# A change to a kernel

A Trainium2 kernel in raw Bass. Each change is traced through the code before it is run; then its result is given, and at the end why.

## The inputs

The reference program's inputs, by name, type and shape:

~~~text
L0_attn_x: float32 [32, 256, 128]
L0_attn_w_qkv: float32 [384, 128]
L0_attn_b_qkv: float32 [384]
L0_attn_w1_write: float32 [64, 128]
L0_attn_w2_write: float32 [64, 128]
L0_attn_w1_read: float32 [64, 128]
L0_attn_w2_read: float32 [64, 128]
L0_attn_w_out: float32 [128, 128]
L0_attn_b_out: float32 [128]
L0_attn_decay_logits: float32 [16]
L0_attn_bias_scale: float32 [16]
L0_ffn_Wg: float32 [128, 8]
L0_ffn_W1: float32 [8, 128, 256]
L0_ffn_W2: float32 [8, 128, 256]
L0_ffn_W3: float32 [8, 256, 128]
L0_c: float32 [32, 128]
L0_wmod: float32 [128, 768]
~~~

## The kernel

This version passes the check below. Parts that the changes do not touch are left out, as marked.

~~~python
import concourse.bass as bass
from concourse import mybir
from contextlib import ExitStack
fp32 = mybir.dt.float32
f32r = mybir.dt.float32r
bf16 = mybir.dt.bfloat16
i32 = mybir.dt.int32
u32 = mybir.dt.uint32
ALU = mybir.AluOpType
ACT = mybir.ActivationFunctionType
AX = mybir.AxisListType
P = 128
NB, T, D = 32, 256, 128
H, DH, PD = 16, 8, 4
NT = T // P
E, HF = 8, 256
NS, NM, NR = 6, 14, 6
# ... lines 18 to 26 left out
RAW0 = NS * NM
TOP = NS * NV
SCALE = float(DH) ** -0.5
# ... lines 30 to 33 left out
        self.sem, self.per = sem, per
def wait(eng, signal, batch, k=None):
# ... lines 36 to 52 left out
GROUPS = [(0, 2), (2, 10), (10, 26), (26, NB)]
# ... lines 54 to 58 left out
def live(batch):
    return not isinstance(batch, int) or 0 <= batch < NB
# ... lines 61 to 70 left out
def iterations(engine, body):
    for b in range(-4, NB + 4):
# ... lines 73 to 75 left out
def build(nc, x, w_qkv, b_qkv, w1_write, w2_write, w1_read, w2_read, w_out, b_out,
          decay_logits, bias_scale, Wg, W1, W2, W3, c, wmod, out):
    with ExitStack() as whole:
        def sb(stack, name, shape, dt=fp32):
            return stack.enter_context(nc.sbuf_tensor(name, shape, dt))
        held = []
        def sem(name):
            held.append(nc.alloc_semaphore(name=name))
            return held[-1]
# ... lines 85 to 92 left out
        x_all = sb(whole, "x_all", [P, NB * NT * D])
# ... lines 94 to 101 left out
        w_lo = sb(whole, "w_lo", [P, E, 2 * HF], f32r)
        w3 = sb(whole, "w3", [P, E, 2, D])
        expert_i = sb(whole, "expert_i", [1, TILES + RING], i32)
        row_i = sb(whole, "row_i", [1, TILES], i32)
        xg = nc.dram_tensor("xg", (XROWS, ROW), fp32).ap()
        yab = nc.dram_tensor("yab", (YROWS, D), fp32).ap()
        kq_rows = [nc.dram_tensor(f"kq_rows{n}", (2, TOP, H, T), bf16).ap() for n in range(2)]
        mod_rows = nc.dram_tensor("mod_rows", (NB, D), fp32).ap()
        mod = sb(whole, "mod", [P, 6, NB])
        ident = sb(whole, "ident", [P, P])
        mod_stored, zeros_stored, w_loaded = sem("mod_stored"), sem("zeros_stored"), sem("w_loaded")
# ... lines 113 to 116 left out
        bias_kq = a("bias_kq", [P, 2])
        gate_bias = a("gate_bias", [P, NB])
# ... lines 119 to 121 left out
        decay = a("decay", [P, H, P])
        line_decay = a("line_decay", [6 * H, 2, P])
# ... lines 124 to 127 left out
        ids = a("ids", [P, NB, NT, 2], i32)
        modr = a("modr", [NB, D])
# ... lines 130 to 140 left out
def setup(nc, stack, sem, sb, v):
    x, mod, ident = v["x"], v["mod"], v["ident"]
    w_proj, decay = v["w_proj"], v["decay"]
    with stack:
# ... lines 145 to 148 left out
        c_raw = s("c_raw", [NB, D])
        wmod_sb = s("wmod_sb", [P, 6 * D])
        bout = s("bout", [P, 1]); bias_qkv = s("bias_qkv", [P, 3 * D]); bias_v = s("bias_v", [P, 1]); bias_out = s("bias_out", [P, 1])
        bscale = s("bscale", [P, H]); zero_rows = s("zero_rows", [P, P], bf16)
        bias_turned = s("bias_turned", [P, 2, D]); log_rep = s("log_rep", [P, 6, H])
        logit = s("logit", [P, H])
        az = s("az", [P, H]); ez = s("ez", [P, H]); lz = s("lz", [P, H]); lam = s("lam", [P, H]); lam2 = s("lam2", [P, H])
        silu_c = s("silu_c", [P, NB])
        dist_i = s("dist_i", [P, P], i32); dist = s("dist", [P, P])
        steps_i = s("steps_i", [P, 2, P], i32); line_log = s("line_log", [6 * H, 1])
        e_i = s("e_i", [P, E], i32); eb_i = s("eb_i", [P, E], i32); ec_i = s("ec_i", [P, E], i32); no_i = s("no_i", [1, TILES], i32)
        tri0 = s("tri0", [P, P]); tri1 = s("tri1", [P, P])
        mask0 = s("mask0", [P, P]); mask1 = s("mask1", [P, P])
        ga_abs = s("ga_abs", [P, 2, NB]); ga_sign = s("ga_sign", [P, 2, NB]); ga_two = s("ga_two", [P, 2, NB])
        tA = stack.enter_context(nc.psum_tensor("tA", [P, 512], fp32))
        tB = stack.enter_context(nc.psum_tensor("tB", [P, 512], fp32))
        tC = stack.enter_context(nc.psum_tensor("tC", [P, 512], fp32))
        tD = stack.enter_context(nc.psum_tensor("tD", [P, 512], fp32))
        ld_w, ld_c, ld_v, ld_x, ld_d = (sem(n) for n in ("ld_w", "ld_c", "ld_v", "ld_x", "ld_d"))
# ... lines 168 to 174 stand in the diff
            @block.sync
            def _(sp):
                sp.dma_start(wq_raw[:], v["w_qkv"].rearrange("(m p) d -> p m d", p=P)).then_inc(ld_w, 16)
                for n, w in enumerate(("w1_write", "w1_read", "w2_write", "w2_read")):
                    sp.dma_start(wl_raw[:, n, :], v[w]).then_inc(ld_w, 16)
                sp.dma_start(wo_raw[:], v["w_out"]).then_inc(ld_w, 16)
# ... lines 181 to 190 stand in the diff
                n = [0]
                def step(ins):
                    ins.then_inc(pool_step, 1)
                    n[0] += 1
                    pool.wait_ge(pool_step, n[0])
                step(nc.gpsimd.memset(ident[:], 0.0))
                nc.gpsimd.affine_select(out=ident[:], in_=ident[:], compare_op=ALU.not_equal, fill=1.0, base=0,
                                        pattern=[[-1, P]], channel_multiplier=1).then_inc(ident_ok, 1)
                step(nc.gpsimd.iota(dist_i[:], pattern=[[1, P]], base=0, channel_multiplier=-1))
                nc.gpsimd.tensor_scalar(dist[:], dist_i[:], 0.0, None, ALU.max)
                step(nc.gpsimd.iota(steps_i[:, 0, :], pattern=[[-1, P]], base=P, channel_multiplier=0))
                step(nc.gpsimd.iota(steps_i[:, 1, :], pattern=[[1, P]], base=0, channel_multiplier=0))
                nc.gpsimd.tensor_copy(v["line_decay"][:], steps_i[0:6 * H]).then_inc(cols_ok, 1)
                step(nc.gpsimd.iota(e_i[:], pattern=[[1, E]], base=0, channel_multiplier=0))
# ... lines 205 to 208 left out
                nc.gpsimd.iota(v["ids"][:], pattern=[[NT, NB], [1, NT], [NB * T, 2]], base=0, channel_multiplier=NB * NT)
                nc.gpsimd.iota(eb_i[:], pattern=[[CAP, E]], base=0, channel_multiplier=0)
                nc.gpsimd.iota(no_i[:], pattern=[[1, TILES]], base=0, channel_multiplier=0)
                nc.gpsimd.memset(tri0[:], 1.0)
                step(nc.gpsimd.iota(ec_i[:], pattern=[[CAP, E]], base=0, channel_multiplier=1))
# ... lines 214 to 216 left out
                step(nc.gpsimd.affine_select(out=tri1[:], in_=tri0[:], compare_op=ALU.is_gt, fill=0.0, base=0,
                                             pattern=[[1, P]], channel_multiplier=-1))
                nc.gpsimd.tensor_copy(v["trib"][:], tri1[:])
                step(nc.gpsimd.memset(v["pads"][:], 0.0))
                step(nc.gpsimd.iota(v["pads"][:, :, D:D + 1].bitcast(i32), pattern=[[P, 16], [0, 1]], base=2 * NB * T,
                                    channel_multiplier=1))
                step(nc.gpsimd.memset(mask0[:], 0.0))
                step(nc.gpsimd.affine_select(out=mask1[:], in_=mask0[:], compare_op=ALU.is_ge, fill=MASK, base=0,
                                             pattern=[[-1, P]], channel_multiplier=1))
# ... lines 226 to 247 stand in the diff
                pe.wait_ge(ld_c, 16 * 2)
                nc.tensor.transpose(tC[:, 256:256 + NB], c_raw[:], ident[0:NB, 0:NB]).then_inc(cT_ok, 1)
                pe.wait_ge(ld_w, 16 * 6)
                for m in range(3):
                    nc.tensor.transpose(tA[:, m * P:(m + 1) * P], wq_raw[:, m, :], ident[:])
                nc.tensor.transpose(tA[:, 3 * P:4 * P], wo_raw[:], ident[:])
# ... lines 254 to 274 stand in the diff
                act.dma_start(wmod_sb[:], v["wmod"]).then_inc(ld_c, 16)
                act.dma_start(logit[:], v["decay_logits"].rearrange("(a n) -> a n", a=1).broadcast_to([P, H])).then_inc(ld_d, 16)
                act.dma_start(bscale[:], v["bias_scale"].rearrange("(a n) -> a n", a=1).broadcast_to([P, H])).then_inc(ld_v, 16)
                act.dma_start(bias_qkv[:], v["b_qkv"].rearrange("(a n) -> a n", a=1).broadcast_to([P, 3 * D])).then_inc(ld_v, 16)
                act.dma_start(bout[:], v["b_out"].rearrange("(p a) -> p a", a=1)).then_inc(ld_v, 16)
                act.dma_start(v["wg_sb"][:], v["Wg"]).then_inc(ld_v, 16)
                act.wait_ge(cT_ok, 1)
                nc.scalar.activation(silu_c[:], tC[:, 256:256 + NB], ACT.Silu).then_inc(silu_ok, 1)
                act.wait_ge(az_ok, 1)
# ... lines 284 to 298 stand in the diff
                def step(ins):
                    ins.then_inc(dve_step, 1)
                    n[0] += 1
                    dve.wait_ge(dve_step, n[0])
                for par in range(2):
                    nc.vector.memset(v["QF"][par].rearrange("p h t -> p (h t)").bitcast(u32), 0)
                dve.wait_ge(ld_d, 16)
                step(nc.vector.tensor_scalar(lam2[:], logit[:], -1.0, None, ALU.mult))
# ... lines 307 to 309 left out
                by_dim = lambda t: t.rearrange("p (h d) -> p d h", d=DH)
                nc.vector.tensor_copy(w_proj[:, 0:P].rearrange("p (d h) -> p d h", d=DH), by_dim(tA[:, P:2 * P]))
                nc.vector.tensor_scalar(w_proj[:, P:2 * P].rearrange("p (d h) -> p d h", d=DH), by_dim(tA[:, 0:P]), SCALE, None, ALU.mult)
                nc.vector.tensor_copy(w_proj[:, 2 * P:3 * P], tA[:, 2 * P:3 * P])
                nc.vector.tensor_copy(v["w_outT"][:], tA[:, 3 * P:4 * P])
                for n4 in range(4):
                    nc.vector.tensor_copy(w_proj[:, 384 + 64 * n4:448 + 64 * n4].rearrange("p (i h) -> p i h", i=PD),
                                          tB[:, 64 * n4:64 * n4 + 64].rearrange("p (h i) -> p i h", i=PD))
                dve.wait_ge(ld_v, 64)
                nc.vector.memset(v["line_scale"][:, 0:NT, :], 1.0)
                nc.vector.tensor_copy(v["line_scale"][:, NT:2 * NT, :], bscale[:].unsqueeze(1).broadcast_to([P, NT, H]))
                dve.wait_ge(ln_ok, 1)
                step(nc.vector.scalar_tensor_tensor(out=lam[:], in0=lam2[:], scalar=0.0, in1=lz[:], op0=ALU.max, op1=ALU.add))
                step(nc.vector.tensor_scalar(ez[:], lam[:], -1.0, None, ALU.mult))
# ... lines 324 to 340 stand in the diff
                    nc.vector.tensor_scalar(mod[:, m, :], mod[:, m, :], 1.0, None, ALU.add)
                gates = mod[:, 2:6:3, :]
                nc.vector.tensor_scalar(ga_sign[:], gates, 0.0, 2.0, ALU.is_ge, ALU.mult)
                step(nc.vector.tensor_scalar(ga_two[:], gates, -1.0, None, ALU.mult))
                step(nc.vector.tensor_tensor(ga_abs[:], ga_two[:], gates, ALU.max))
# ... lines 346 to 351 stand in the diff
    x_all, mod, ident = v["x_all"], v["mod"], v["ident"]
    run, onesb, trib, xg, kq_rows = v["run"], v["onesb"], v["trib"], v["xg"], v["kq_rows"]
    w_proj, w_outT, bias_kq, decay = v["w_proj"], v["w_outT"], v["bias_kq"], v["decay"]
    causal, identb = v["causal"], v["identb"]
    KT2 = 2 * NT
    with stack.enter_context(ExitStack()):
        a = lambda name, shape, dt=fp32: sb(stack, name, shape, dt)
# ... lines 359 to 362 left out
        line_part = a("line_part", [6 * H, 3, 3 * T], bf16)
# ... lines 364 to 376 left out
        st1 = a("st1", [P, 2, NT, 6]); mv1 = a("mv1", [P, NB, NT, 2])
        nm1, nb1, ve1, rs1 = (a(n, [P, NB, NT]) for n in ("nm1", "nb1", "ve1", "rs1"))
# ... lines 379 to 411 left out
        is_past = by_tile(decay)
# ... lines 413 to 415 left out
        w_hi, w_lo, expert_i, row_i, pads = v["w_hi"], v["w_lo"], v["expert_i"], v["row_i"], v["pads"]
# ... lines 417 to 427 left out
        line_decayed, line_high, line_rested, line_mid, line_low = (
            signal(n) for n in ("line_decayed", "line_high", "line_rested", "line_mid", "line_low"))
# ... lines 430 to 432 left out
        peak_step, peaked = signal("peak_step", 4), signal("peaked", 2)
        peak_split = signal("peak_split", 4)
        peak_loaded = [signal(f"peak_loaded{n}", 16) for n in range(2)]
        inc_ready, weighed = signal("inc_ready", 8), signal("weighed", 8)
        sc_ready, added, exped, pv_ready = (signal(n, 8) for n in ("sc_ready", "added", "exped", "pv_ready"))
        head_out = signal("head_out", 2)
        recip = signal("recip", 2)
# ... lines 440 to 445 stand in the diff
            sem(n) for n in ("counted", "table_step", "pads_known", "padded", "w_high"))
        flat = cross[:].rearrange("p k x -> p (k x)")
        triple = 3 * H
        cross_first = flat[:, 0:16 * triple].rearrange("p (k x) -> p k x", k=2)[:, :, 0:6 * triple] \
            .rearrange("p k (t x) -> p k t x", t=NT)[:, :, :, 0:triple].rearrange("p k t (r h) -> p k t r h", h=H)
        cross_last = flat[:, triple:13 * triple].rearrange("p (k x) -> p k x", k=2) \
# ... lines 452 to 462 left out
        with nc.Block() as block:
            @block.sync
            def _(sp):
                def hold(signal, batch, k=None):
                    wait(sp, signal, batch, k)
                    settle(sp, sp_settled)
                def slots(par, kq, rows):
                    if rows == "raw":
                        return kq_rows[par][kq, RAW0:TOP].rearrange("(s r) h t -> (r h) s t", s=NS)
                    main = kq_rows[par][kq, 0:RAW0].rearrange("(s r) h t -> r h s t", s=NS)
                    main = main[0:DH] if rows == "dims" else main[DH:NM]
                    return main.rearrange("r h s t -> (r h) s t")
                def spread(dst, parts, kq, done):
                    for s0, count, part in COMP_K if kq == 0 else COMP_Q:
                        src = parts[:, part:part + 1].broadcast_to([parts.shape[0], count, parts.shape[2]]) if kq == 0 else parts[:, 0:count]
                        sp.dma_start(dst[:, s0:s0 + count], src).then_inc(done, 16)
                def store_dims(jb, par):
                    hold(dim_low, jb)
                    for kq in range(2):
                        spread(slots(par, kq, "dims"), dim_part[:, :, kq], kq, dims_stored.sem)
                def store_lines(jb, par):
                    hold(line_low, jb)
                    for kq in range(2):
                        half = slice(kq * P, kq * P + P)
                        spread(slots(par, kq, "raw"), line_part[:, :, kq * T:(kq + 1) * T], kq, lines_stored.sem)
                        spread(slots(par, kq, "decayed")[:, :, half], line_part[:, :, 2 * T + kq * P:2 * T + (kq + 1) * P], kq, lines_stored.sem)
                def load_rows(jb, par, half):
# ... lines 490 to 494 left out
                    for quarter in (2 * half, 2 * half + 1):
                        heads = slice(4 * quarter, 4 * quarter + 4)
                        done = rows_loaded[quarter].sem
                        sp.dma_start(KT[par][0:TOP, heads, :], kq_rows[par][0, :, heads, :]).then_inc(done, 16)
                        sp.dma_start(QF[par][0:RAW0, heads, :], kq_rows[par][1, 0:RAW0, heads, :]).then_inc(done, 16)
                        sp.dma_start(QI[par][RAW0:TOP, heads, :], kq_rows[par][1, RAW0:TOP, heads, :]).then_inc(done, 16)
                def load_peaks(jb, par, half):
                    hold(used[f"max{half}"], jb)
                    sp.dma_start(QF[par][TOP:TOP + 3, 8 * half:8 * half + 8, :], peakT[half][:]).then_inc(peak_loaded[half].sem, 16)
                def body(b, par):
                    if live(b):
                        load_peaks(b, par, 1)
                    if live(b + 1):
                        load_rows(b + 1, 1 - par, 1)
                    if live(b + 2):
                        store_lines(b + 2, par)
                    if live(b + 1):
                        load_peaks(b + 1, 1 - par, 0)
                    if live(b + 2):
# ... lines 514 to 519 stand in the diff
                iterations(sp, body)
                sp.dma_start(xg[E * CAP:XROWS, :].rearrange("(n p) d -> p n d", p=P), pads[:, 8:16, :]).then_inc(padded, 16)
                sp.wait_ge(pads_known, 1)
                pad(sp, mybir.EngineType.SP, range(0, 4))
                sp.wait_ge(padded, 16 * (E + 1))
            @block.tensor
            def _(pe):
# ... lines 527 to 535 left out
                def scores(b, par, p):
# ... lines 537 to 539 left out
                    for n in range(2):
# ... lines 541 to 543 left out
                        last = nc.tensor.matmul(diagonal(sc, n), causal[:], identb[:].unsqueeze(1).broadcast_to([P, 2, P]),
                                                start=False, stop=True)
                    last.then_inc(sc_ready.sem, 1)
                def prescores(b, par, p):
# ... lines 548 to 550 left out
                    for n in range(2):
# ... lines 552 to 554 left out
                        last = nc.tensor.matmul(diagonal(pre, n), identb[:], causal[:].unsqueeze(1).broadcast_to([P, 2, P]),
# ... lines 556 to 571 left out
                def job(n, b, par):
# ... lines 573 to 579 left out
                    if name == "norm":
                        wait(pe, normed, jb)
                        for t in range(NT):
                            last = nc.tensor.transpose(B[:, t * P:(t + 1) * P], xhat[:, t, :], ident[:])
                    elif name == "kq":
# ... lines 585 to 596 left out
                    elif name == "lineT":
                        wait(pe, line_turn, jb)
                        for k in range(KT2):
                            last = nc.tensor.transpose(B[0:6 * H, k * P:(k + 1) * P], line_tok[:, k].rearrange("p c h -> p (c h)"),
                                                       ident[:])
# ... lines 602 to 612 left out
                    elif name[:-1] == "head":
                        wait(pe, head_out, jb, int(name[-1]) + 1)
                        for t in range(NT):
                            for quad in range(2):
                                last = nc.tensor.transpose(B[:, (2 * t + quad) * P:(2 * t + quad + 1) * P],
                                                           headT[:, quad * T + t * P:quad * T + (t + 1) * P], ident[:])
                    elif name == "attnT":
                        wait(pe, used["head1"], jb)
                        for t in range(NT):
                            last = nc.tensor.transpose(B[:, t * P:(t + 1) * P], attn[:, t, :], ident[:])
# ... lines 623 to 625 left out
                    elif name == "res":
                        wait(pe, used["out"], jb)
                        settle(pe, pe_settled)
                        for t in range(NT):
                            blk = slice(t * P, (t + 1) * P)
                            nc.tensor.matmul(B[:, blk], ident[:], x_all[:, span(jb * T + t * P, P)], start=True, stop=False)
                            last = nc.tensor.matmul(B[:, blk], yT[:, blk], ident[:], start=False, stop=True)
                    elif name == "norm2":
                        wait(pe, normed2, jb)
                        for t in range(NT):
                            last = nc.tensor.transpose(B[:, t * P:(t + 1) * P], xhat2[:, t, :], ident[:])
                    elif name == "back":
                        wait(pe, used["norm2"], jb)
                        for t in range(NT):
                            last = nc.tensor.transpose(B[:, t * P:(t + 1) * P], h2T[:, t * P:(t + 1) * P], ident[:])
                    elif name == "rank":
# ... lines 642 to 646 left out
                        nc.tensor.matmul(B[:, 0:NT * E].rearrange("p (t e) -> p t e", t=NT), ident[:],
                                         v["ebase"][:].unsqueeze(1).broadcast_to([P, NT, E]), start=False, stop=False)
                        last = nc.tensor.matmul(B[:, 0:NT * E].rearrange("p (t e) -> p t e", t=NT), onesb[:],
                                                run[:].unsqueeze(1).broadcast_to([P, NT, E]), start=False, stop=True)
# ... lines 651 to 678 left out
                def jobs(b, par, p, place):
                    for n, (slot, where, _, _, _) in enumerate(JOBS):
# ... lines 681 to 684 left out
                wait(pe, run_added, NB - 1)
                wait(pe, maxed, NB - 1)
                nc.tensor.matmul(pre[:, 0, 0:E], onesb[:], run[:], start=True, stop=True).then_inc(counted, 1)
            @block.vector
            def _(dve):
                def body(b, par):
                    for p in range(8):
                        if p == 0 and live(b) and not live(b - 1):
                            weigh(b, 0)
                        if live(b):
# ... lines 695 to 697 left out
                            nc.vector.tensor_tensor(diag, diag, tt[p % 2][:], ALU.add).then_inc(added.sem, 1)
# ... lines 699 to 716 left out
                        if b == NB + 1:
                            weights_rest(p)
                def weights_rest(e):
                    dve.wait_ge(w_high, e + 1)
                    nc.vector.tensor_tensor(w_lo[:, e, :], w_lo[:, e, :].bitcast(fp32), w_hi[:, e, :].bitcast(fp32), ALU.subtract)
                def bank_copies(b, p):
                    if p == 3 and live(b - 3):
                        jb = b - 3
                        wait(dve, ready["rank"], jb)
                        wait(dve, slots_ready, jb - 1)
                        B = bank[BANK["rank"]]
                        nc.vector.tensor_tensor(
# ... lines 729 to 734 stand in the diff
                        tt[p % 2][:], inc[:], decay[:, 2 * p:2 * p + 2, :].unsqueeze(2).broadcast_to([P, 2, NT, P]),
                        ALU.mult).then_inc(weighed.sem, 1)
                def first_stats(batches):
                    for jb in batches:
                        wait(dve, var, jb - 2)
                        for t in range(NT):
# ... lines 741 to 746 left out
                def extras(b, par, p):
                    if p == 0 and live(b - 3):
                        jb = b - 3
                        wait(dve, route_step, jb, 2)
                        nc.vector.tensor_tensor(
                            hot[:], v["iota8"][:].unsqueeze(1).unsqueeze(1).broadcast_to([P, NT, 2, E]),
                            topi[:, :, 0:2].unsqueeze(3).broadcast_to([P, NT, 2, E]), ALU.is_equal)\
# ... lines 754 to 772 left out
                    if p == 4 and live(b + 3):
# ... lines 774 to 779 left out
                        nc.vector.tensor_scalar(norm_half[:], norm_sq[:], 1e-24, -0.5, ALU.max, ALU.mult).then_inc(clamped.sem, 1)
                    if p == 3 and live(b - 3):
# ... lines 782 to 788 left out
                        nc.vector.tensor_scalar(eg1[:], egap[:], 1.0, None, ALU.add).then_inc(route_step.sem, 1)
# ... lines 790 to 792 left out
                        for t in range(NT):
                            last = nc.vector.tensor_scalar(mine[:, t, 1, D + 1:D + 2], egap[:, t:t + 1], mine[:, t, 0, D + 1:D + 2], None, ALU.mult)
# ... lines 795 to 822 left out
                def heads_norm(jb, half):
# ... lines 824 to 826 left out
                    nc.vector.reciprocal(rden[:], B[:, :, :, DH]).then_inc(recip.sem, 1)
# ... lines 828 to 830 left out
                    nc.vector.tensor_tensor(
                        attn[:, :, 64 * half:64 * half + 64].rearrange("p t (q d) -> p t q d", d=DH), B[:, :, :, 0:DH],
                        rden[:].unsqueeze(3).broadcast_to([P, NT, 8, DH]), ALU.mult).then_inc(used[f"head{half}"].sem, 1)
# ... lines 834 to 839 left out
                def step(ins):
                    ins.then_inc(table_step, 1)
                    n[0] += 1
                    dve.wait_ge(table_step, n[0])
# ... lines 844 to 846 left out
                step(nc.vector.memset(expert_i[:], 0))
                dve.wait_ge(counted, 1)
                nc.vector.tensor_tensor(pad_at[:], pre[:, 0, 0:E], v["ecol"][:], ALU.add).then_inc(pads_known, 1)
                step(nc.vector.tensor_scalar(count_i[:], pre[0:1, 0, 0:E], float(P - 1), None, ALU.add))
                step(nc.vector.tensor_scalar(tiles_i[:], count_i[:], 7, None, ALU.logical_shift_right))
# ... lines 852 to 867 left out
            def _(act):
                def evacuate(name, jb, par):
# ... lines 870 to 872 left out
                    if name == "norm":
                        wait(act, ready["v"], jb - 2)
                        nc.scalar.activation(hT[par][:, 1:T + 1], B[:, 0:T], ACT.Identity, bias=mod[:, 0, one(jb)],
                                             scale=mod[:, 1, one(jb)]).then_inc(done, 1)
# ... lines 877 to 882 left out
                    elif name == "lineT":
                        wait(act, line_low, jb - 1)
                        nc.scalar.activation(line_val[:, 0:2 * T], B[0:6 * H, :], ACT.Copy).then_inc(done, 1)
                    elif name == "lines":
                        wait(act, outered, jb - 1)
                        nc.scalar.activation(lines[:], B[:, :].rearrange("p (t s i) -> p s t i", t=NT, s=4), ACT.Copy).then_inc(done, 1)
                    elif name == "v":
                        wait(act, pv_ready, jb - 2)
                        nc.scalar.activation(VP[par][:, :, :, 0:DH], B[:, 0:T].rearrange("p (t h d) -> p t h d", t=NT, d=DH),
                                             ACT.Copy).then_inc(done, 1)
                    elif name[:-1] == "max":
                        half = int(name[-1])
                        wait(act, peak_loaded[half], jb - 1)
                        nc.scalar.activation(peakT[half][:], B[0:24, 0:T], ACT.Copy, scale=-1.0).then_inc(done, 1)
                    elif name == "res":
                        nc.scalar.activation(x_all[:, span(jb * T, T)], B[:, 0:T], ACT.Copy).then_inc(done, 1)
                    elif name == "attnT":
                        nc.scalar.activation(attnT[:], B[:, 0:T], ACT.Copy).then_inc(done, 1)
                    elif name == "out":
                        wait(act, ready["res"], jb - 1)
                        nc.scalar.activation(yT[:], B[:, 0:T], ACT.Identity, bias=v["gate_bias"][:, one(jb)],
                                             scale=mod[:, 2, one(jb)]).then_inc(done, 1)
                    elif name == "norm2":
                        wait(act, ready["back"], jb - 1)
                        nc.scalar.activation(h2T[:], B[:, 0:T], ACT.Identity, bias=mod[:, 3, one(jb)],
                                             scale=mod[:, 4, one(jb)]).then_inc(done, 1)
                    elif name == "back":
                        wait(act, scattered, jb - 2)
                        nc.scalar.activation(stage[par][:, :, :, 0:D], B[:, 0:T].rearrange("p (t d) -> p t d", t=NT).unsqueeze(2)
                                             .broadcast_to([P, NT, 2, D]), ACT.Copy).then_inc(done, 1)
# ... lines 913 to 917 left out
                def exponentials(b, p):
                    wait(act, added, b, p + 1)
                    wait(act, pv_ready, b, p - 3)
                    nc.scalar.activation(PT[p % 4][:], sc[:, :, 0:3 * P], ACT.Exp).then_inc(exped.sem, 1)
                def heads_out(jb, half):
                    wait(act, pv_ready, jb, 4 * half + 4)
                    wait(act, ready[f"head{1 - half}"], jb if half else jb - 1)
                    nc.scalar.activation(headT[:], pv[:, :, :].rearrange("p q t -> p (q t)"),
                                         ACT.Copy).then_inc(head_out.sem, 1)
                def body(b, par):
                    for p in range(8):
# ... lines 929 to 942 left out
                        if p == 0 and live(b + 2):
                            wait(act, line_decayed, b + 2)
                            wait(act, lines_stored, b + 1)
                            nc.scalar.activation(line_part[:, 0, :], line_val[:], ACT.Copy).then_inc(line_high.sem, 1)
                        if p == 2 and live(b + 2):
                            wait(act, line_rested, b + 2)
                            nc.scalar.activation(line_part[:, 1, :], line_rest[:], ACT.Copy).then_inc(line_mid.sem, 1)
# ... lines 950 to 952 left out
                        if p == 2 and live(b - 3):
                            wait(act, route_step, b - 3, 1)
                            wait(act, probs, b - 4)
                            for t in range(NT):
                                last = nc.scalar.activation(egap[:, t:t + 1], top[:, t, 0:1], ACT.Exp, bias=top[:, t, 1:2], scale=-1.0)
                            last.then_inc(gap_exp.sem, 1)
                        if p == 3 and live(b + 3):
                            wait(act, used["kq"], b + 3)
                            wait(act, dims_stored, b + 2)
                            nc.scalar.activation(dim_part[:, 0], dim_val[:], ACT.Copy).then_inc(dim_high.sem, 1)
                        if p == 4 and live(b - 2):
                            evacuate("norm2", b - 2, par)
                        if p == 5 and live(b + 3):
                            wait(act, clamped, b + 3)
                            nc.scalar.activation(norm_ln[:], norm_half[:], ACT.Ln, scale=-2.0).then_inc(logged.sem, 1)
                            wait(act, logged, b + 3)
                            wait(act, newton_step, b + 2)
                            nc.scalar.activation(root[:], norm_ln[:], ACT.Exp, scale=-0.5).then_inc(rooted.sem, 1)
                            wait(act, rooted, b + 3)
                            nc.scalar.activation(newton[0][:], root[:], ACT.Square).then_inc(root_squared.sem, 1)
                        if p == 7 and live(b + 3):
                            wait(act, dim_rested, b + 3)
                            nc.scalar.activation(dim_part[:, 1], dim_rest[:], ACT.Copy).then_inc(dim_mid.sem, 1)
                        if p == 7 and live(b + 4):
                            group = [n for n, (lo, hi) in enumerate(GROUPS) if lo <= b + 4 < hi][0]
                            wait(act, shift, group)
                            normalise(b + 4, rs1[:, b + 4], nb1[:, b + 4], xhat, ready["norm"], normed)
                        if b == NB:
                            weights_first(p)
                def weights_first(e):
                    if e == 0:
                        act.wait_ge(v["w_loaded"], 16 * 3)
                        wait(act, sc_ready, NB - 1)
                        wait(act, pre_ready, NB - 1)
                    nc.scalar.activation(w_hi[:, e, :], w_lo[:, e, :].bitcast(fp32), ACT.Copy).then_inc(w_high, 1)
                def normalise(jb, rs, nb, xhat, read, done):
                    wait(act, read, jb - 1)
                    settle(act, act_settled)
                    for t in range(NT):
                        last = nc.scalar.activation(xhat[:, t, :], x_all[:, span(jb * T + t * D, D)], ACT.Identity,
                                                    bias=nb[:, t:t + 1], scale=rs[:, t:t + 1])
# ... lines 994 to 1000 left out
            def _(pool):
                def body(b, par):
                    for p in range(8):
# ... lines 1004 to 1027 left out
                        if p == 5 and live(b + 3):
                            line_values(b + 3)
                            wait(pool, dim_high, b + 3)
                            nc.gpsimd.tensor_tensor(dim_rest[:], dim_val[:], dim_part[:, 0], ALU.subtract).then_inc(dim_rested.sem, 1)
                        if p == 6 and live(b - 3):
                            scatter(b - 3, 1 - par, 2)
                        if p == 7 and live(b - 3):
# ... lines 1035 to 1040 stand in the diff
                            wait(pool, dim_mid, b + 3)
                            nc.gpsimd.tensor_tensor(dim_part[:, 2], dim_rest[:], dim_part[:, 1], ALU.subtract).then_inc(dim_low.sem, 1)
                def first_inverse(group):
                    lo, hi = GROUPS[group]
                    wait(pool, var, hi - 1)
                    nc.gpsimd.tensor_scalar(ve1[:, lo:hi], mv1[:, lo:hi, :, 1], EPS, None, ALU.add).then_inc(norm_step.sem, 1)
                    nc.gpsimd.tensor_scalar(nm1[:, lo:hi], mv1[:, lo:hi, :, 0], -1.0, None, ALU.mult).then_inc(norm_step.sem, 1)
                    wait(pool, norm_step, group)
                    nc.gpsimd.tensor_tensor(rs1[:, lo:hi], ve1[:, lo:hi], v["neg_half"][:, 0:1].unsqueeze(2).broadcast_to([P, hi - lo, NT]),
                                            ALU.pow).then_inc(rstd.sem, 1)
                    wait(pool, rstd, group)
                    nc.gpsimd.tensor_tensor(nb1[:, lo:hi], nm1[:, lo:hi], rs1[:, lo:hi], ALU.mult).then_inc(shift.sem, 1)
                def inverse_std(jb, var, mv, ve, nm, stepped, rs, done, nb, shift, last_read):
                    wait(pool, var, jb)
                    settle(pool, pool_settled)
                    nc.gpsimd.tensor_scalar(ve[:], mv[:, :, 1], EPS, None, ALU.add).then_inc(stepped.sem, 1)
                    nc.gpsimd.tensor_scalar(nm[:], mv[:, :, 0], -1.0, None, ALU.mult).then_inc(stepped.sem, 1)
# ... lines 1058 to 1061 left out
                    nc.gpsimd.tensor_tensor(nb[:], nm[:], rs[:], ALU.mult).then_inc(shift.sem, 1)
# ... lines 1063 to 1081 left out
                def count_run(jb):
                    wait(pool, ready["rank"], jb)
                    nc.gpsimd.tensor_tensor(run[:], run[:], hot_sum[:, 0, :], ALU.add).then_inc(run_half.sem, 1)
                    wait(pool, run_half, jb)
                    nc.gpsimd.tensor_tensor(run[:], run[:], hot_sum[:, 1, :], ALU.add).then_inc(run_added.sem, 1)
# ... lines 1087 to 1097 left out
                def outer_products(jb):
# ... lines 1099 to 1101 left out
                    for n in range(2):
                        p1 = lines[:, n].rearrange("p t (i h) -> p t i h", h=H)
                        p2 = lines[:, 2 + n].rearrange("p t (j h) -> p t j h", h=H)
                        for t in range(NT):
                            last = nc.gpsimd.tensor_tensor(
                                outer[:, NT * n + t].rearrange("p (i j) h -> p i j h", i=PD),
                                p1[:, t].unsqueeze(2).broadcast_to([P, PD, PD, H]), p2[:, t].unsqueeze(1).broadcast_to([P, PD, PD, H]),
                                ALU.mult)
                    last.then_inc(outered.sem, 1)
                def crosses(jb):
# ... lines 1112 to 1116 left out
                    for r, (f0, f1) in enumerate(((11, 14), (13, 7), (6, 9))):
                        last = nc.gpsimd.tensor_tensor(cross_last[:, :, :, r, :], by_kind[:, :, :, f0, :], by_kind[:, :, :, f1, :], ALU.subtract)
                    last.then_inc(crossed.sem, 1)
                def line_values(jb):
                    wait(pool, root_squared, jb)
                    a0, a1 = newton
                    nc.gpsimd.tensor_tensor(a1[:], a0[:], norm_half[:], ALU.mult).then_inc(newton_step.sem, 1)
                    wait(pool, newton_step, jb, 1)
                    nc.gpsimd.tensor_tensor(a0[:], a1[:], three_halves[:].unsqueeze(2).broadcast_to([P, KT2, H]), ALU.add)\
                      .then_inc(newton_step.sem, 1)
                    wait(pool, newton_step, jb, 2)
                    nc.gpsimd.tensor_tensor(a1[:], a0[:], root[:], ALU.mult).then_inc(newton_step.sem, 1)
                    wait(pool, newton_step, jb, 3)
                    nc.gpsimd.tensor_tensor(a0[:], a1[:], v["line_scale"][:], ALU.mult).then_inc(newton_step.sem, 1)
                    wait(pool, newton_step, jb, 4)
                    wait(pool, ready["lineT"], jb - 1)
                    nc.gpsimd.tensor_tensor(line_tok[:].rearrange("p (k t) r h -> p k t r h", k=2),
                                            cross_all.rearrange("p k t (r h) -> p k t r h", h=H),
                                            a0[:].rearrange("p (k t) h -> p k t h", k=2).unsqueeze(3).broadcast_to([P, 2, NT, 6, H]), ALU.mult)\
                      .then_inc(line_turn.sem, 1)
                def decayed(jb):
                    wait(pool, used["lineT"], jb)
                    nc.gpsimd.tensor_tensor(
                        line_val[:, 2 * T:3 * T].rearrange("p (n k) -> p n k", n=2),
                        line_val[:, 0:2 * T].rearrange("p (n k) -> p n k", n=4)[:, 0:4:3, :],
                        v["line_decay"][:], ALU.mult).then_inc(line_decayed.sem, 1)
                pool.wait_ge(init, 1)
                iterations(pool, body)
                wait(pool, scattered, NB - 1)
def experts(nc, whole, sb, sem, signal, v):
    H2 = 2 * HF
    x_all, xg, yab = v["x_all"], v["xg"], v["yab"]
    ident, w_hi, w_lo, w3, expert_i, row_i = v["ident"], v["w_hi"], v["w_lo"], v["w3"], v["expert_i"], v["row_i"]
    QN = NB * NT // 4
    with whole.enter_context(ExitStack()) as stack:
        a = lambda name, shape, dt=fp32: sb(stack, name, shape, dt)
        gate_row = a("gate_row", [P, NB, D])
# ... lines 1154 to 1198 left out
        with nc.Block() as block:
            @block.sync
            def _(sp):
                def body(i, count):
                    for r in range(count):
                        row, = known(mybir.EngineType.SP, row_i, one(tile_at(i, r)), XROWS - P)
                        if not (isinstance(i, int) and i == 0):
                            wait(sp, y_sent[r % 8], i - 1, 16 * (r // 8 + 1))
                        sp.dma_start(xt[r][:], xg[span(row, P), :]).then_inc(x_loaded[r].sem, 16)
                tiles(sp, body)
                for n in range(8):
                    sp.wait_ge(y_sent[n].sem, 16 * (TILES // 8))
                for o in range(8):
                    sp.dma_start(ya[o // 2][:, eighth(o)], yab_rows[0, :, o * QN // 2:(o + 1) * QN // 2]).then_inc(y_loaded[o], 16)
                for c in range(16):
                    q, n = quarter(c)
                    wait(sp, summed, c)
                    sp.dma_start(outd[:, 2 * c:2 * c + 2], ya[q][:, n].rearrange("p (b t) d -> p b t d", t=NT)).then_inc(stored, 16)
                sp.wait_ge(stored, 16 * 16)
            @block.tensor
            def _(pe):
                def turn_x(i, r):
                    wait(pe, x_loaded[r % RING], i + r // RING)
                    wait(pe, x_low, i, r - 1)
                    nc.tensor.transpose(xT[r % 2][:, 0:P], xt[r % RING][:, 0:D], ident[:]).then_inc(x_turned.sem, 1)
# ... lines 1224 to 1274 left out
            def _(act):
                nc.scalar.preload_act_table(ACT.Silu)
                def x_first(i, r):
                    wait(act, x_turned, i, r + 1)
                    nc.scalar.activation(x_hi[r % 2][:], xT[r % 2][:, 0:P], ACT.Copy).then_inc(x_high.sem, 1)
                def body(i, count):
                    for r in range(count):
# ... lines 1282 to 1288 left out
                        if (i, r) == (1, 0):
                            act.dma_start(gate_row[:].rearrange("p b d -> p (b d)"),
                                          v["mod_rows"].unsqueeze(0).broadcast_to([P, NB, D])).then_inc(gates_loaded, 16)
                def keep_h(i, r):
                    wait(act, h_turned, i, r + 1)
                    wait(act, y_ready, i, r - 1)
                    nc.scalar.activation(hidT[r % 2][:], hT[r % 2][:, 0:HF], ACT.Copy).then_inc(h_kept.sem, 1)
# ... lines 1296 to 1304 left out
            def _(dve):
# ... lines 1306 to 1317 left out
                def body(i, count):
                    for r in range(count):
                        wait(dve, silued, i, r + 1)
                        wait(dve, h_turned, i, r - 1)
                        nc.vector.tensor_tensor(hid[r % 2][:], silu[r % 2][:], up[r % 2][:, HF:H2], ALU.mult).then_inc(hidden.sem, 1)
# ... lines 1323 to 1332 left out
                def gate(c):
# ... lines 1334 to 1338 left out
                    else:
                        dve.wait_ge(y_loaded[c // 2], 32)
                        nc.vector.tensor_tensor(ya[q][:, n], ya[q][:, n], yb[q][:, n], ALU.add).then_inc(added.sem, 1)
                        wait(dve, added, c // 4)
                        total = mine
                    nc.vector.tensor_tensor(mine, total, gate_row[:, 2 * c:2 * c + 2].unsqueeze(2).broadcast_to([P, 2, NT, D]),
                                            ALU.mult).then_inc(gated.sem, 1)
                def add_x(c):
                    q, n = quarter(c)
                    wait(dve, gated, c)
                    nc.vector.tensor_tensor(ya[q][:, n], ya[q][:, n], x_all[:, c * 512:(c + 1) * 512].rearrange("p (n d) -> p n d", d=D),
                                            ALU.add).then_inc(summed.sem, 1)
# ... lines 1351 to 1380 left out
~~~

## The check

Each version is built for the chip and then run in the instruction-level simulator with its race detector on. The run must end, and the outputs must be finite and agree with the reference within bounds. A version can fail by a data race, a semaphore race, a deadlock, NaN or inf, wrong values, a read of memory that it has not written, or a refusal by the build. The simulator fills memory that was never written with NaN and refuses most reads of bytes that still belong to an earlier tile. The race detector takes semaphore waits and drains, with what follows from them, as order. Queue order serves between TensorE's matmuls and transposes, except in the row-tile case below; on another engine it does not order a compute instruction's write after an earlier compute instruction's read, whatever the distance. It also counts as data races, when nothing orders them, two engines on one PSUM bank and 32-partition quadrant, reads included; two matmuls from different row tiles of one tiling mode into one bank and quadrant; and two Pool instructions in which different Q7 cores both read or both write the same 16 partitions, the cores being counted from each operand's start partition. A wait on an engine's compute instruction covers its earlier compute instructions. Most reads of SBUF or PSUM bytes last written under another tensor's name are refused, padding included.

## Change 1, to the kernel above

~~~diff
--- before.py
+++ after.py
@@ -168,7 +168,8 @@
         pool_step, ident_ok, cols_ok = (sem(n) for n in ("pool_step", "ident_ok", "cols_ok"))
         wT_ok, cT_ok, silu_ok, mod_ok = (sem(n) for n in ("wT_ok", "cT_ok", "silu_ok", "mod_ok"))
         az_ok, ln_ok, arg_ok, exp_ok = (sem(n) for n in ("az_ok", "ln_ok", "arg_ok", "exp_ok"))
-        dve_step, act_step, setup_done = sem("dve_step"), sem("act_step"), sem("setup_done")
+        dve_step, act_step = sem("dve_step"), sem("act_step")
+        zeros_ok = sem("zeros_ok")
         gates_ok, rows_ok, columns_ok, out_bias_ok = sem("gates_ok"), sem("rows_ok"), sem("columns_ok"), sem("out_bias_ok")
         xd = x.rearrange("b (t p) d -> p (b t) d", p=P)
         with nc.Block() as block:
@@ -181,10 +182,6 @@
                 for n in range(8):
                     k = NB * NT // 8
                     sp.dma_start(v["x_all"][:, n * k * D:(n + 1) * k * D].rearrange("p (n d) -> p n d", d=D), xd[:, n * k:(n + 1) * k, :]).then_inc(ld_x, 16)
-                w_raw = v["w_lo"][:].bitcast(fp32).rearrange("p e (n h) -> p e n h", n=2)
-                for n, w in enumerate(("W1", "W2")):
-                    sp.dma_start(w_raw[:, :, n, :], v[w].rearrange("e p h -> p e h")).then_inc(v["w_loaded"], 16)
-                sp.dma_start(v["w3"][:], v["W3"].rearrange("e (m p) d -> p e m d", p=P)).then_inc(v["w_loaded"], 16)
                 sp.wait_ge(ld_x, 128)
             @block.gpsimd
             def _(pool):
@@ -226,22 +223,13 @@
                 nc.gpsimd.tensor_copy(v["causal"][:], mask1[:])
                 nc.gpsimd.wait_ge(ident_ok, 1)
                 step(nc.gpsimd.tensor_copy(v["identb"][:], ident[:]))
-                step(nc.gpsimd.memset(zero_rows[:], 0.0))
-                for par in range(2):
-                    for kq, half in ((0, 1), (1, 0)):
-                        main = v["kq_rows"][par][kq, 0:RAW0].rearrange("(s r) h t -> r h s t", s=NS)[DH:NM]
-                        pool.dma_start(main.rearrange("r h s t -> (r h) s t")[:, :, half * P:half * P + P],
-                                       zero_rows[0:6 * H].unsqueeze(1).broadcast_to([6 * H, NS, P])).then_inc(v["zeros_stored"], 16)
+                nc.gpsimd.memset(zero_rows[:], 0.0).then_inc(zeros_ok, 1)
                 ones_pair = 0x3F803F80
                 step(nc.gpsimd.memset(v["QI"][1][:].rearrange("p h t -> p (h t)").bitcast(u32), 0))
                 for m in range(2):
                     step(nc.gpsimd.memset(v["KT"][m][96:P].rearrange("p h t -> p (h t)").bitcast(u32), ones_pair))
                     step(nc.gpsimd.memset(v["VP"][m][:], 0.0))
                     step(nc.gpsimd.memset(v["VP"][m][:, :, :, DH:DH + 1], 1.0))
-                pool.wait_ge(exp_ok, 1)
-                nc.gpsimd.affine_select(out=decay[:], in_=decay[:], compare_op=ALU.is_gt, fill=0.0, base=0,
-                                        pattern=[[0, H], [1, P]], channel_multiplier=-1).then_inc(setup_done, 1)
-                pool.wait_ge(setup_done, 1)
             @block.tensor
             def _(pe):
                 pe.wait_ge(ident_ok, 1)
@@ -254,21 +242,21 @@
                 for n in range(4):
                     last = nc.tensor.transpose(tB[:, n * 64:(n + 1) * 64], wl_raw[:, n, :], ident[0:64, 0:64])
                 last.then_inc(wT_ok, 1)
+                pe.wait_ge(silu_ok, 1)
+                for m in range(6):
+                    last = nc.tensor.matmul(tC[:, m * NB:(m + 1) * NB], wmod_sb[:, m * D:(m + 1) * D], silu_c[:],
+                                            start=True, stop=True)
+                last.then_inc(mod_ok, 1)
                 pe.wait_ge(az_ok, 2)
                 for n in range(2):
                     nc.tensor.matmul(tD[:, n:n + 1], bias_turned[:, n], ident[:, 0:1], start=True, stop=True)
                 nc.tensor.matmul(tD[:, 2:3], bias_qkv[:, 2 * D:3 * D], ident[:, 0:1], start=True, stop=True)
                 nc.tensor.matmul(tD[0:6 * H, 3:4], log_rep[:].rearrange("p c h -> p (c h)"), ident[:, 0:1],
                                  start=True, stop=True).then_inc(columns_ok, 1)
+                pe.wait_ge(gates_ok, 1)
+                nc.tensor.transpose(tA[0:NB, 0:D], mod[:, 5, :], ident[:]).then_inc(rows_ok, 1)
                 pe.wait_ge(columns_ok, 2)
                 nc.tensor.matmul(tD[:, 4:5], v["w_outT"][:], bias_v[:], start=True, stop=True).then_inc(out_bias_ok, 1)
-                pe.wait_ge(silu_ok, 1)
-                for m in range(6):
-                    last = nc.tensor.matmul(tC[:, m * NB:(m + 1) * NB], wmod_sb[:, m * D:(m + 1) * D], silu_c[:],
-                                            start=True, stop=True)
-                last.then_inc(mod_ok, 1)
-                pe.wait_ge(gates_ok, 1)
-                nc.tensor.transpose(tA[0:NB, 0:D], mod[:, 5, :], ident[:]).then_inc(rows_ok, 1)
             @block.scalar
             def _(act):
                 act.dma_start(c_raw[:], v["c"]).then_inc(ld_c, 16)
@@ -284,15 +272,23 @@
                 nc.scalar.activation(ez[:], az[:], ACT.Exp, scale=-1.0).then_inc(act_step, 1)
                 act.wait_ge(act_step, 1)
                 nc.scalar.activation(lz[:], ez[:], ACT.Ln, bias=1.0).then_inc(ln_ok, 1)
-                act.wait_ge(arg_ok, 1)
-                nc.scalar.activation(v["line_decay"][:], v["line_decay"][:], ACT.Exp, scale=line_log[:]).then_inc(act_step, 1)
-                nc.scalar.activation(decay[:], decay[:], ACT.Exp).then_inc(exp_ok, 1)
+                act.wait_ge(zeros_ok, 1)
+                for par in range(2):
+                    for kq, half in ((0, 1), (1, 0)):
+                        main = v["kq_rows"][par][kq, 0:RAW0].rearrange("(s r) h t -> r h s t", s=NS)[DH:NM]
+                        act.dma_start(main.rearrange("r h s t -> (r h) s t")[:, :, half * P:half * P + P],
+                                      zero_rows[0:6 * H].unsqueeze(1).broadcast_to([6 * H, NS, P])).then_inc(v["zeros_stored"], 16)
                 act.wait_ge(ld_v, 64)
                 act.wait_ge(rows_ok, 1)
-                nc.scalar.activation(v["modr"][:], tA[0:NB, 0:D], ACT.Copy)\
-                  .then_inc(act_step, 1)
-                act.wait_ge(act_step, 3)
+                nc.scalar.activation(v["modr"][:], tA[0:NB, 0:D], ACT.Copy).then_inc(act_step, 1)
+                act.wait_ge(act_step, 2)
                 act.dma_start(v["mod_rows"], v["modr"][:]).then_inc(v["mod_stored"], 16)
+                act.wait_ge(columns_ok, 2)
+                nc.scalar.activation(v["line_decay"][:], v["line_decay"][:], ACT.Exp, scale=line_log[:])
+                act.wait_ge(arg_ok, 1)
+                nc.scalar.activation(decay[:], decay[:], ACT.Exp).then_inc(exp_ok, 1)
+                act.wait_ge(exp_ok, 1)
+                act.wait_ge(v["zeros_stored"], 16 * 4)
             @block.vector
             def _(dve):
                 n = [0]
@@ -324,17 +320,6 @@
                 for m in range(2):
                     nc.vector.tensor_copy(bias_turned[:, m].rearrange("p (d h) -> p d h", d=DH), by_dim(bias_qkv[:, (1 - m) * D:(2 - m) * D]))
                 nc.vector.tensor_copy(log_rep[:], ez[:].unsqueeze(1).broadcast_to([P, 6, H])).then_inc(az_ok, 1)
-                dve.wait_ge(cols_ok, 1)
-                dve.wait_ge(columns_ok, 1)
-                nc.vector.tensor_copy(line_log[:], tD[0:6 * H, 3:4])
-                nc.vector.tensor_copy(v["bias_kq"][:, 0:1], tD[:, 0:1])
-                nc.vector.tensor_scalar(v["bias_kq"][:, 1:2], tD[:, 1:2], SCALE, None, ALU.mult)
-                nc.vector.tensor_copy(bias_v[:], tD[:, 2:3]).then_inc(columns_ok, 1)
-                dve.wait_ge(out_bias_ok, 1)
-                step(nc.vector.tensor_tensor(bias_out[:], tD[:, 4:5], bout[:], ALU.add))
-                for h in range(H):
-                    last = nc.vector.tensor_scalar(decay[:, h, :], dist[:], ez[:, h:h + 1], None, ALU.mult)
-                last.then_inc(arg_ok, 1)
                 dve.wait_ge(mod_ok, 1)
                 step(nc.vector.tensor_copy(mod[:], tC[:, 0:6 * NB].rearrange("p (m b) -> p m b", b=NB)))
                 for m in (1, 4):
@@ -346,6 +331,17 @@
                 step(nc.vector.tensor_scalar(ga_two[:], ga_abs[:], 0.25, None, ALU.max))
                 step(nc.vector.tensor_scalar(ga_abs[:], ga_sign[:], 1.0, None, ALU.subtract))
                 nc.vector.tensor_tensor(gates, ga_abs[:], ga_two[:], ALU.mult).then_inc(gates_ok, 1)
+                dve.wait_ge(cols_ok, 1)
+                dve.wait_ge(columns_ok, 1)
+                nc.vector.tensor_copy(line_log[:], tD[0:6 * H, 3:4])
+                nc.vector.tensor_copy(v["bias_kq"][:, 0:1], tD[:, 0:1])
+                nc.vector.tensor_scalar(v["bias_kq"][:, 1:2], tD[:, 1:2], SCALE, None, ALU.mult)
+                nc.vector.tensor_copy(bias_v[:], tD[:, 2:3]).then_inc(columns_ok, 1)
+                for h in range(H):
+                    last = nc.vector.tensor_scalar(decay[:, h, :], dist[:], ez[:, h:h + 1], None, ALU.mult)
+                last.then_inc(arg_ok, 1)
+                dve.wait_ge(out_bias_ok, 1)
+                step(nc.vector.tensor_tensor(bias_out[:], tD[:, 4:5], bout[:], ALU.add))
                 dve.wait_ge(gates_ok, 1)
                 step(nc.vector.tensor_scalar(v["gate_bias"][:], mod[:, 2, :], bias_out[:], None, ALU.mult))
 def attend(nc, whole, stack, sb, sem, signal, v):
@@ -440,6 +436,7 @@
         route_step = signal("route_step", 5)
         gap_exp, probs, hot_added, slots_ready, run_added = (
             signal(n) for n in ("gap_exp", "probs", "hot_added", "slots_ready", "run_added"))
+        decay_cut = sem("decay_cut")
         numbered, run_half = signal("numbered"), signal("run_half")
         scattered = signal("scattered", 64)
         counted, table_step, pads_known, padded, w_high = (
@@ -514,6 +511,10 @@
                         load_rows(b + 2, par, 0)
                     if live(b + 3):
                         store_dims(b + 3, 1 - par)
+                w_raw = v["w_lo"][:].bitcast(fp32).rearrange("p e (n h) -> p e n h", n=2)
+                for n, w in enumerate(("W1", "W2")):
+                    sp.dma_start(w_raw[:, :, n, :], v[w].rearrange("e p h -> p e h")).then_inc(v["w_loaded"], 16)
+                sp.dma_start(v["w3"][:], v["W3"].rearrange("e (m p) d -> p e m d", p=P)).then_inc(v["w_loaded"], 16)
                 sp.wait_ge(v["mod_stored"], 16)
                 sp.wait_ge(v["zeros_stored"], 16 * 4)
                 sp.wait_ge(init, 1)
@@ -729,6 +730,8 @@
                             slot_pick[:], hot[:], B[:, 0:NT * E].rearrange("p (t e) -> p t e", t=NT).unsqueeze(2)
                             .broadcast_to([P, NT, 2, E]), ALU.mult).then_inc(used["rank"].sem, 1)
                 def weigh(b, p):
+                    if (b, p) == (0, 0):
+                        dve.wait_ge(decay_cut, 1)
                     wait(dve, inc_ready, b, p + 1)
                     wait(dve, added, b, p - 1)
                     nc.vector.tensor_tensor(
@@ -1035,6 +1038,9 @@
                             scatter(b - 3, 1 - par, 3)
                         if b < 0 and p == 7:
                             first_inverse(b + 4)
+                        if (b, p) == (-4, 7):
+                            nc.gpsimd.affine_select(out=decay[:], in_=decay[:], compare_op=ALU.is_gt, fill=0.0, base=0,
+                                                    pattern=[[0, H], [1, P]], channel_multiplier=-1).then_inc(decay_cut, 1)
                         if p == 7 and live(b - 2):
                             number(b - 2, par)
                         if p == 7 and live(b + 3):
~~~

### Trace

1. Hunks in order.
- Setup semaphores: `setup_done` goes, `zeros_ok` arrives.
- Setup SP: the W1, W2 and W3 loads (`w_loaded`, 3 x 16) leave.
- Setup Pool: the `zero_rows` memset increments `zeros_ok` without `step`; its four DMAs leave; the final `affine_select` on `decay` leaves.
- Setup PE: the modulation matmuls (tC) move ahead of the `az_ok` wait; the gate transpose (tA) moves ahead of `columns_ok` 2.
- Setup ACT: issues the zero DMAs; `act_step` target 3 becomes 2; both Exp calls move to the end; waits on `exp_ok` and `zeros_stored` are added.
- Setup DVE: the tD block and the `decay` products move after the gates.
- Attend: `decay_cut` is allocated; SP loads the weights after defining `body`; `weigh(0, 0)` waits on `decay_cut`; Pool cuts `decay` at (-4, 7).

2. Does the new order in setup form a cycle? PE's `pe.wait_ge(silu_ok, 1)` needs ACT's Silu, which needs only `cT_ok`, raised earlier on PE, and the loads. ACT issues Silu before its `az_ok` wait, so PE advances to `mod_ok`. `wT_ok` has already been raised, so DVE can do its weight copies. DVE's `ln_ok` needs ACT's Ln, which needs `az_ok` at 1. DVE then raises `az_ok` to 2 and waits on `mod_ok`, which PE raises without needing `az_ok`. PE does the tD matmuls (`columns_ok` = 1) and waits on `gates_ok`, which DVE raises before it looks at `columns_ok`. PE transposes and raises `rows_ok`; DVE sees `columns_ok` 1 and raises it to 2; PE writes `tD[:, 4:5]` and raises `out_bias_ok`; DVE finishes. No cycle there.

3. ACT in the same graph: after Ln it waits on `zeros_ok`, which Pool raises without waiting on ACT. Then `rows_ok` comes from step 2, `columns_ok` 2 from DVE, and `arg_ok` from DVE, whose products do not depend on ACT's later work. Nothing earlier in the graph needs `exp_ok`. ACT reaches its end.

4. Semaphore arithmetic. `act_step`: `ez` makes 1 and `modr` makes 2, since `line_decay` no longer increments; `act.wait_ge(act_step, 2)` matches. `columns_ok`: PE adds 1 first, and DVE adds its 1 only after waiting for 1, so value 2 has one meaning for PE and ACT. `pool_step`: the memset raises `zeros_ok` instead, and `n[0]` grows only inside `step`, so the counts agree. `zeros_stored`: four DMAs, one wait at 64. The Trainium skill's DMA page warns that an intermediate value does not say which transfer landed; only the full total is awaited here, as with `w_loaded` at 48.

5. PSUM. tC: ACT reads columns 256 to 287 and raises `silu_ok` before PE writes 0 to 191, and DVE reads after `mod_ok`. The c_raw transpose with K = 32 and the K = 128 matmuls share a bank, but `silu_ok` orders them. tA: PE's gate transpose overwrites columns DVE copied into `w_proj`; `gates_ok` comes from a later DVE instruction, so those reads are covered. ACT reads tA after `rows_ok`, while PE's next target is tD. tD: DVE's four readers precede the `columns_ok` increment to 2, PE writes `tD[:, 4:5]` after it, and DVE reads after `out_bias_ok`. No bank is shared at one time.

6. SBUF operands moved. Does `line_decay`'s Exp still see Pool's copy and `line_log`? ACT waits `columns_ok` 2; DVE wrote `line_log` before that and had waited `cols_ok`. Both follow by transitivity, without `arg_ok`. `dist` is written by Pool ahead of the instruction that raises `cols_ok`, so the products read finished data; `ez` was finished by a `step`. `bias_v` for PE is written by the instruction that raises `columns_ok`, and `w_outT` is earlier on DVE. `bias_out` is stepped before `gate_bias` reads it, and `mod[:, 2]` is guarded by `gates_ok`. `gate_bias` is itself stepped, so DVE ends clean.

7. End of the setup block. Does anything outlive the temporary tensors? `zero_rows` is a DMA source on ACT's queue, and ACT ends with `act.wait_ge(v["zeros_stored"], 16 * 4)`, so the source has been read. The `line_decay` Exp has no increment, yet the later `decay` Exp raises `exp_ok`, which ACT awaits; that covers the earlier one. Pool's last instruction is a `step`. `modr` outlives setup through `v` and is followed by SP's `mod_stored` wait. The block exit itself is not printed.

8. The zero DMAs: source `zero_rows[0:96]` broadcast to [96, 6, 128] in bf16, destination bf16 DRAM with (r h) = 6 x 16 = 96 rows. No cast and no accumulate, so the hardware queue of ACT may issue it; 576 short runs are far below the 65,535 limit. The four regions are disjoint in `par` and `kq`.

9. The weight loads in attend. Destination `w_lo` and `w3` live in `whole`. First printed reader: `weights_first(0)` at b = NB, after `act.wait_ge(v["w_loaded"], 16 * 3)`. DVE's `weights_rest` waits `w_high`, so it follows. `w3`'s reader in experts is not printed, but that phase comes after a block in which ACT has waited for all 48. SP's DMAs carry their own semaphore and need no other engine. `v[...]` keys are those setup used.

10. The moved cut. Pool at (-4, 7): `first_inverse(0)` runs, then `affine_select` on `decay` in place, starting at partition 0, so each core keeps its 16 partitions; its neighbours touch `nb1`, not `decay`. ACT's Exp was awaited by `exp_ok` in setup. Readers: `weigh` is the only printed instruction that reads it. Its first printed call is `weigh(b, 0)` at b = 0, p = 0, behind `dve.wait_ge(decay_cut, 1)`; later calls follow on DVE. Pool's (-4, 7) needs `var` for batches 0 and 1, raised by DVE well before b = 0, so no new cycle.

11. One alias: `is_past = by_tile(decay)`. The definition of `by_tile` and every use of `is_past` are in left-out lines. A use on DVE after `weigh(0, 0)` would be covered; one in a batch-ahead stage, such as at b = -1, or on another engine would be covered only if something else orders it after the cut. The printed prescores mask their diagonal with `causal`, which gives no sign of such a use. This stays open.

12. `decay_cut` and `zeros_ok` against `setup_done` add one semaphore; the total is not printed. No SBUF or PSUM grows.

13. Weighing up: the printed lines show no cycle, unordered pair or wrong count. The riskiest new access is Pool's late in-place cut of `decay` against DVE's first `weigh`, closed by `dve.wait_ge(decay_cut, 1)`. What remains is an unseen early use of `is_past`, which could be a data race. The forecast is a pass.

Verdict before the run: it passes the check (chance of passing: 78 in 100).

### Result

The version passed the check. It also gave the right result on a Trainium2 chip.

## Why change 1 passed

A near version failed with a data race:

~~~text
RaceCondition: Single-core race (core 0)
WRITE(line_part) without proper synchronization with prior op READ(zero_rows) that updates zeros_stored to 64, but this WRITE only waited on zeros_stored >= 0. The prior op is SDMA packets on HWDGE queue of Activation (qActDynamicHW) engines 0,1,2,3,4,5,6,7,8,9,10,11,12,13,14,15 (#10 on engine 0).
Prior Instruction I-178 : ACT DMACopy out=[dt.bfloat16@kq_rows1_set+524288:[[256, 96], [57344, 6], [1, 128]]] in=[dt.bfloat16@zero_rows_set:[[128, 96], [0, 6], [1, 128]]] queue=qActDynamicHW mode=Copy oob_is_err=True cce_op=AluOpType.bypass single_packet=False ant_dge_precooked=True  update:S[zeros_stored]+=16
[cut]
~~~

From that version to this one:

~~~diff
--- before.py
+++ after.py
@@ -289,4 +289,5 @@
                 nc.scalar.activation(decay[:], decay[:], ACT.Exp).then_inc(exp_ok, 1)
                 act.wait_ge(exp_ok, 1)
+                act.wait_ge(v["zeros_stored"], 16 * 4)
             @block.vector
             def _(dve):
~~~

The easiest place to break is the life of `zero_rows`. It belongs to the setup stack, and the change moves its four DMAs from Pool's queue to ACT's, where they are issued after `act.wait_ge(zeros_ok, 1)`. A DMA goes on reading its source after it is issued, while ACT proceeds to the end of setup; the freed bytes are then given to attend's tensors.

The line that keeps this right is `act.wait_ge(v["zeros_stored"], 16 * 4)` at the end of ACT's setup block. The near version differs by that line alone. Its message names a WRITE of `line_part` against the READ of `zero_rows` by I-178, an ACT DMACopy that raises `zeros_stored` to 64, with the writer having waited only for 0. So `line_part` took over bytes of `zero_rows`. SP's later `sp.wait_ge(v["zeros_stored"], 16 * 4)` in attend does not order that writer.

The rule is in the message, and the DMA page agrees: the data has landed only when the full increment has arrived. The other moved accesses hold too; the late cut of `decay` is ordered by `dve.wait_ge(decay_cut, 1)` before the first `weigh`.

The trace in hindsight. Step 7 decided it: it asked whether anything outlives the temporary tensors and closed `zero_rows` with the `zeros_stored` wait, the line the near version lacks. Step 13 ranked the cut of `decay` as riskiest; that access is closed by the line it quotes, but the near run shows the fault at `zero_rows`. The counts hold on recounting: `act_step` 2, `columns_ok` 2, `zeros_stored` 64, `w_loaded` 48, and 96 x 6 = 576 runs.

Step 11 rested on left-out lines, the uses of `is_past`; the pass shows no unordered early use in the simulated run. Step 7 left the block exit unseen, and step 9 the reader of `w3`; the run found no fault at either. Step 4 counts one wait on `zeros_stored`, where the printed code has two, ACT's in setup and SP's in attend, both at 64; its point that only the full total is awaited stands.

To carry over. When DMAs from a temporary buffer move to another queue or lose a later wait, check that something waits for their full completion count before the buffer's bytes are given to another tensor.
